# A change to a kernel

A Trainium2 kernel in raw Bass. Each change is traced through the code before it is run; then its result is given, and at the end why.

## The inputs

From the reference program:

~~~python
kernel_name = 'mk_gnn_preln_d4_gnn_r8_6a350a'
~~~

The reference program's inputs, by name, type and shape:

~~~text
x: float32 [6250, 128]
src: int32 [100000]
dst: int32 [100000]
L0_gnn_W1: float32 [3, 128, 128]
L0_gnn_b1: float32 [3, 128]
L0_gnn_W2: float32 [3, 128, 128]
L0_gnn_b2: float32 [3, 128]
L0_gnn_g: float32 [3, 2, 128]
L0_gnn_be: float32 [3, 2, 128]
L0_gnn_rm: float32 [3, 2, 128]
L0_gnn_rv: float32 [3, 2, 128]
L1_gnn_W_msg: float32 [128, 128]
L1_gnn_b_msg: float32 [128]
L1_gnn_W_att: float32 [256, 1]
L1_gnn_b_att: float32 [1]
L1_gnn_W_ih: float32 [384, 128]
L1_gnn_b_ih: float32 [384]
L1_gnn_W_hh: float32 [384, 128]
L1_gnn_b_hh: float32 [384]
L1_gnn_gamma: float32 [128]
L1_gnn_beta: float32 [128]
L2_gnn_enc_w1: float32 [128, 128]
L2_gnn_enc_b1: float32 [128]
L2_gnn_enc_w2: float32 [128, 128]
L2_gnn_enc_b2: float32 [128]
L2_gnn_conv_w: float32 [5, 128, 128]
L2_gnn_gru_wih: float32 [384, 128]
L2_gnn_gru_whh: float32 [384, 128]
L2_gnn_gru_bih: float32 [384]
L2_gnn_gru_bhh: float32 [384]
L2_gnn_dec_w1: float32 [128, 128]
L2_gnn_dec_b1: float32 [128]
L2_gnn_dec_w2: float32 [128, 128]
L2_gnn_dec_b2: float32 [128]
L3_gnn_W: float32 [128, 128]
L3_gnn_b: float32 [128]
~~~

## The kernel

This version passes the check below. Parts that the changes do not touch are left out, as marked.

~~~python
from collections import defaultdict
from contextlib import ExitStack, contextmanager
from dataclasses import dataclass
import numpy as np
import concourse.bass as bass
from concourse import mybir
F32 = mybir.dt.float32
BF16 = mybir.dt.bfloat16
U8 = mybir.dt.uint8
U16 = mybir.dt.uint16
I16 = mybir.dt.int16
F16 = mybir.dt.float16
# ... lines 13 to 19 left out
D = 128
P = 128
NB = -(-N // P)
NP = NB * P
# ... lines 24 to 33 left out
PAIR = 2 * P
NCHUNK = (NB + 1) // 2
ROW = NCHUNK * PAIR
# ... lines 37 to 62 left out
LEAVE = {"first": 0, "relu": 3, "second": 4, "shift": 7, "seen": 7, "root": 8, "even": 11, "turned": 12, "state": 15, "message": 16, "score": 17,
         "sent": 19, "scored": 20}
ENTER = {"normal": 0, "turned": 0, "added": 2, "root": 3, "even": 5, "back": 5, "plain": 7, "coded": 7, "code": 9, "encoded": 10, "entered": 12, "source": 12}
EVERY = 4
# ... lines 67 to 72 stand in the diff
PAD_KEY = 0x28000000
MAGIC = float(3 << 22)
EDGE_P, EDGE_L = 125, 800
# ... lines 76 to 78 left out
NBUCKET = NB * NCHUNK
BG = -(-NBUCKET // P)
# ... lines 81 to 87 left out
GROUP = 8
# ... lines 89 to 115 left out
def scratch(nc, ctx, name, shape, dt=F32):
    return ctx.enter_context(nc.sbuf_tensor(f"{name}_{nc.next_id()}", shape, dt))
class Count:
    def __init__(self, engine, sem):
        self.engine, self.sem, self.n = engine, sem, 0
    def up(self):
        self.n += 1
        return 1
class Sorter:
    def __init__(self, ch):
        self.ch, self.e = ch, ch.engine
# ... lines 127 to 134 left out
    def turn(self, source, target, bit, c0=0, c1=FREE, falls=True):
# ... lines 136 to 138 left out
        for n in range(2 if falls else 1):
            (a, b), (lo, hi) = runs(source, n), runs(target, n)
            turned, kept = (b, a) if n == 0 else (a, b)
            self.e.scalar_tensor_tensor(lo, turned, -1.0, kept, ALU.mult, ALU.min).then_inc(self.ch.sem, self.ch.up())
# ... lines 143 to 149 stand in the diff
    row_of, code_of, order, codes, orders_by, marks_by = hot
# ... lines 151 to 157 stand in the diff
        raw = sb("raw", [P, nm, P])
        ends = net.hN[:, 0:4 * 2 * EDGE_L].rearrange("p (t n l) -> p t n l", t=4, l=EDGE_L)[0:EDGE_P]
        edges, near, high, low = ends[:, 0].bitcast(I32), ends[:, 1], ends[:, 2].bitcast(I32), ends[:, 3]
# ... lines 161 to 166 left out
        start_row = net.aggT[:, 4 * FREE:4 * FREE + BG * P].bitcast(I32)
        start_col = sb("start_col", [P, BG], I32)
        number_row = sb("number_row", [P, BG * P], I32)
        number_col = sb("number_col", [P, BG], I32)
# ... lines 171 to 185 left out
        over = sb("over", [P, BG], BF16)
# ... lines 187 to 193 left out
        def _(e):
# ... lines 195 to 197 left out
            e.memset(net.xN[P - 32:P, FULL_K * P:NP], 0.0).then_inc(s["pad"], 1)
# ... lines 199 to 220 left out
            e.tensor_copy(order[:, :], order_i[:, :]).then_inc(ch.sem, ch.up())
            e.tensor_scalar(codes[:, :], order_i[:, :], 256.0, None, ALU.mult).then_inc(ch.sem, ch.up())
# ... lines 223 to 299 left out
            e.wait_ge(s["total"], 1)
            e.tensor_scalar(tile_f[:, :], ps[:, 7, 0:BG], -1.0, 0.0, ALU.add, ALU.max).then_inc(ch.sem, ch.up()); e.wait_ge(ch.sem, ch.n)
# ... lines 302 to 313 left out
            e.wait_ge(s["rooted"], 1)
            net.rsqrt(ch, inv, mv[:, :, 1], root[:, :], off)
            e.scalar_tensor_tensor(off, mv[:, :, 0], -1.0, inv, ALU.mult, ALU.mult).then_inc(ch.sem, ch.up())
            for g in range(0, BG, 4):
                cols = slice(g * P, min(g + 4, BG) * P)
                words, bit, twice, other, spot = (t[:, cols] for t in (keys.bitcast(I32), bits, double, others, place))
                e.wait_ge(s["kcopied"], g // 4 + 1)
# ... lines 321 to 329 left out
                e.scalar_tensor_tensor(row_of[:, cols], other, 512.0, bit, ALU.mult, ALU.add).then_inc(ch.sem, ch.up())
                e.tensor_tensor(code_of[:, cols], spot, twice, ALU.add).then_inc(ch.sem, ch.up())
                if g + 8 >= BG and g + 4 < BG:
                    for c in range(BG):
                        e.wait_ge(s[f"slot{c}"], 16)
                    e.tensor_scalar(over_i[:, :, :], slots[:, :, P:SLOT_KEYS].bitcast(I32), 15, None,
                                    ALU.logical_shift_right).then_inc(ch.sem, ch.up()); e.wait_ge(ch.sem, ch.n)
                    e.tensor_tensor(over[:, :], over_i[:, :, :].rearrange("p c a -> p (c a)"), number_col[:, :], ALU.is_equal)\
                        .then_inc(s["over"], 1)
            e.wait_ge(s["over"], 2)
            e.tensor_reduce(most[:, :], ps[:, 6, 0:BG], mybir.AxisListType.X, ALU.max).then_inc(ch.sem, ch.up()); e.wait_ge(ch.sem, ch.n)
            e.tensor_scalar(many, most[:, :], 0.5, None, ALU.is_gt).then_inc(ch.sem, ch.up())
            e.wait_ge(ch.sem, ch.n)
        @block.gpsimd
        def _(e):
# ... lines 345 to 353 left out
            e.iota(order_i[:, :], pattern=[[1, P]], base=0, channel_multiplier=0).then_inc(s["orders"], 1)
            e.iota(number_row[:, :], pattern=[[1, BG * P]], base=KEY_BASE >> 15, channel_multiplier=0)\
                .then_inc(s["orders"], 1)
# ... lines 357 to 364 stand in the diff
                e.indirect_dma_start(out=tiles[:, c, :], out_offset=None,
                                     in_=keys_dram.rearrange("(t l) -> t l", l=TILE),
                                     in_offset=bass.IndirectOffsetOnAxis(ap=tile_i[:, c:c + 1], axis=0))\
                    .then_inc(s[f"tile{c}"], 16)
            for c in range(BG):
                e.wait_ge(s["dve"], first_at[c])
                e.indirect_dma_start(out=slots[:, c, :], out_offset=None,
                                     in_=keys_dram.rearrange("(t l) -> t l", l=1),
                                     in_offset=bass.IndirectOffsetOnAxis(ap=first_i[:, c:c + 1], axis=0))\
                    .then_inc(s[f"slot{c}"], 16)
        @block.sync
        def _(e):
            for n, ends in enumerate((src, dst)):
# ... lines 378 to 384 left out
        def _(e):
# ... lines 386 to 403 left out
            ins.then_inc(s["total"], 1)
            e.wait_ge(s["wkept"], nm)
            for c in range(BG):
                e.wait_ge(s[f"slot{c}"], 16)
                ins = e.transpose(ps[:, 2 + c // 4, c % 4 * P:(c % 4 + 1) * P], slots[:, c, 0:P], net.ident[:, :])
                if c % 4 == 3 or c == BG - 1:
                    ins.then_inc(s["kturned"], 1)
            e.wait_ge(s["over"], 1)
            e.matmul(ps[:, 6, 0:BG], ones[:, :], over[:, :], start=True, stop=True).then_inc(s["over"], 1)
        @block.scalar
        def _(e):
# ... lines 415 to 431 left out
            e.copy(orders_by[:, :, :], order[:, :].rearrange("p (f a) -> p f a", a=1).to_broadcast([P, P, NCHUNK]))\
                .then_inc(s["lists"], 1)
            e.copy(marks_by[:, :, :].rearrange("p h (t q) -> p h t q", q=RUN),
                   codes[:, :].rearrange("p (h a q) -> p h a q", a=1, q=RUN).to_broadcast([P, P // RUN, NCHUNK, RUN]))\
                .then_inc(s["lists"], 1)
# ... lines 437 to 442 left out
            e.wait_ge(s["dve"], spread_at[0])
            e.activation(root[:, :], mv[:, :, 1], ACT.Sqrt, bias=net.eps[:, 0:1]).then_inc(s["rooted"], 1)
            for g in range(3):
                n = min(4, BG - 4 * g)
                e.wait_ge(s["kturned"], g + 1)
                e.copy(keys[:, 4 * g * P:(4 * g + n) * P], ps[:, 2 + g, 0:n * P]).then_inc(s["kcopied"], 1)
            e.wait_ge(s["lists"], 2)
def fill_counts(nc, net, count, hot, seen, stored):
    ps = net.ps
    row_of, code_of, codes_by, orders_by, marks_by = hot
    inv, off = seen
# ... lines 454 to 456 left out
    with ExitStack() as tmp, stage(nc, "left", "apart", "right", "mm", "out", "spread", "normal", "turned", "state") as (block, s):
        left = [scratch(nc, tmp, f"left{u}", [P, P, NCHUNK], BF16) for u in (0, 1)]
        apart = [scratch(nc, tmp, f"apart{u}", [P, P // RUN, NCHUNK * RUN], I16) for u in (0, 1)]
        right = [scratch(nc, tmp, f"right{u}", [P, P // RUN, NCHUNK, RUN], BF16) for u in (0, 1)]
        rows = [net.aggT[:, u * ROW // 4:(u + 1) * ROW // 4].bitcast(U16) for u in (0, 1)]
        def of_block(table, k, run):
            row = table[:, k * NCHUNK * run:(k + 1) * NCHUNK * run]
            return row.rearrange("p (a f) -> p a f", a=1).to_broadcast([P, P // run, NCHUNK * run])
# ... lines 465 to 467 left out
        def _(e):
            for k in range(NB):
# ... lines 470 to 473 left out
                e.tensor_tensor(apart[u][:, :, :], marks_by[:, :, :], of_block(codes_by, k, RUN), ALU.bitwise_xor).then_inc(s["apart"], 1)
                e.tensor_tensor(left[u][:, :, :], orders_by[:, :, :], of_block(row_of, k, 1), ALU.is_equal).then_inc(s["left"], 1)
# ... lines 476 to 478 left out
        def _(e):
            for k in range(NB):
# ... lines 481 to 494 left out
                e.transpose(ps[:, TURN, 0:P], net.hN[:, k * P:(k + 1) * P], net.ident[:, :]).then_inc(s["turned"], 1)
        @block.scalar
        def _(e):
            def spread(k):
                b0, b1 = k * NCHUNK, (k + 1) * NCHUNK
                e.copy(codes_by[:, b0 * RUN:b1 * RUN].rearrange("p (b q) -> p b q", q=RUN),
                       code_of[:, b0:b1].rearrange("p (b a) -> p b a", a=1).to_broadcast([P, NCHUNK, RUN])).then_inc(s["spread"], 1)
# ... lines 502 to 506 left out
            for k in range(NB):
                e.activation(net.hN[:, k * P:(k + 1) * P], net.xN[:, k * P:(k + 1) * P], ACT.Relu, scale=inv[:, k:k + 1],
                             bias=off[:, k:k + 1]).then_inc(s["normal"], 1)
                if k >= 2:
                    e.wait_ge(stored[k % 2], 16 * (k // 2))
# ... lines 512 to 522 left out
        def _(e):
            for k in range(NB):
                e.wait_ge(s["out"], groups * (k + 1))
                e.dma_start(count[k * P:(k + 1) * P, :], rows[k % 2].bitcast(U8)).then_inc(stored[k % 2], 16)
def count_anything(nc, net, src, dst, count, more):
# ... lines 528 to 531 left out
    with ExitStack() as ctx:
        def sb(name, shape, dt):
            return scratch(nc, ctx, name, shape, dt)
# ... lines 535 to 548 left out
        index = [sb(f"index{b}", [P, GROUP], U32) for b in (0, 1)]
# ... lines 550 to 682 left out
    with ExitStack() as ctx:
# ... lines 684 to 688 left out
        with nc.Fori(0, NB) as k:
            for half in (0, 1):
                n, lead = HALF_COLS[half], LEAD[half]
                size = n + lead
                with stage(nc, "dve", "load", "cut", "stored") as (block, s):
                    @block.sync
                    def _(e):
# ... lines 696 to 698 left out
                        for p in range(PLANES):
                            to = count[bass.ds(k * P, P), half * HALF_BYTES:half * HALF_BYTES + size] if p == 0 else \
                                more[bass.ds(k * P + (p - 1) * NP, P), half * HALF_BYTES:half * HALF_BYTES + size]
                            e.dma_start(to, cut[p][:, 0:size]).then_inc(s["stored"], 16)
                        e.wait_ge(s["stored"], PLANES * 16)
                    @block.vector
                    def _(e):
                        ch = Count(e, s["dve"])
# ... lines 707 to 711 left out
                        for p in range(PLANES):
                            e.tensor_scalar(digit[:, 0:size], whole_i[:, 0:size], 8 * p, 255, ALU.logical_shift_right,
                                            ALU.bitwise_and).then_inc(ch.sem, ch.up()); e.wait_ge(ch.sem, ch.n)
                            e.tensor_copy(cut[p][:, 0:size].rearrange("p (t f u) -> p t u f", u=2, f=P),
# ... lines 716 to 722 stand in the diff
        row_of, code_of = sb("row_of", [P, BG * P], BF16), sb("code_of", [P, BG * P], I16)
        orders_by = sb("orders_by", [P, P, NCHUNK], BF16)
# ... lines 725 to 731 stand in the diff
    def __init__(self, nc, ctx):
        self.nc, self.ctx = nc, ctx
        sb = self.sb
        self.hT = sb("hT", [P, NP])
        self.xN = sb("xN", [P, NP])
        self.ident = sb("ident", [P, P])
        self.zero = sb("zero", [P, 512], BF16)
        self.eps = sb("eps", [P, 1])
        self.root_power = sb("root_power", [P, 2])
        self.hN = sb("hN", [P, 2 * NP])
        self.aggT = sb("aggT", [P, NP])
        self.ps = ctx.enter_context(nc.psum_tensor("ps", [P, 8, 512], F32))
    def use_counts(self, ctx, count, more):
        self.count, self.more = count, more
        self.ring = scratch(self.nc, ctx, "ring", [P, SLOTS, HALF_BYTES], U8)
    def sb(self, name, shape, dt=F32):
        return self.ctx.enter_context(self.nc.sbuf_tensor(name, shape, dt))
# ... lines 749 to 769 left out
    def norm(self, add):
# ... lines 771 to 773 left out
        with ExitStack() as tmp, stage(nc, *names, credited=credited) as (block, s):
# ... lines 775 to 787 left out
            def _(e):
# ... lines 789 to 799 left out
                with e.Fori(0, NSLAB) as i:
                    for u, (_, nb) in enumerate(PARTS):
                        e.wait_ge(s[f"normed{u}"], i + 1)
                        e.sem_inc(s["passed"])
                        e.wait_ge(s[f"stored{u}"], i + 1)
# ... lines 805 to 857 left out
            def _(e):
# ... lines 859 to 866 left out
                with e.Fori(0, NSLAB) as i:
                    for u, (b0, nb) in enumerate(PARTS):
                        e.wait_ge(s[f"turned_h{u}"], i + 2)
                        e.sem_inc(s["passed"])
                        e.activation(self.hT[:, cols(i, u)], ps[:, 2 + u, 0:nb * P], ACT.Relu)\
                            .then_inc(s[f"stored{u}"], 1)
    def messages(self, msg, w, bias, column_bias, column_out):
        nc, ps = self.nc, self.ps
        with ExitStack() as tmp, stage(nc, "passed", "dve", *pairs("cut"), credited=pairs("made", "taken")) as (block, s):
# ... lines 876 to 900 left out
            def _(e):
                ch = Count(e, s["dve"])
                with e.Fori(0, NSLAB) as i:
                    for u, (b0, nb) in enumerate(PARTS):
                        e.wait_ge(s[f"made{u}"], i + 2)
                        e.sem_inc(s["passed"])
                        for g in (0, 1):
# ... lines 908 to 911 left out
                            e.tensor_tensor(out, made[:, :, 0:D], b3, ALU.add).then_inc(ch.sem, ch.up())
                            e.tensor_scalar(column_out[:, bass.ds(k, n)].rearrange("p (b a) -> p b a", a=1),
                                                   made[:, :, D:D + 1], column_bias, None, ALU.add).then_inc(ch.sem, ch.up())
# ... lines 915 to 939 left out
    def sum_over(self, plane, w=None, add_self=False, load=(), prepare_act=None, prepare_dve=None):
        nc, ps = self.nc, self.ps
        turns = NB // SLOTS
        first = plane == 0
# ... lines 944 to 949 left out
        with ExitStack() as tmp, stage(nc, *names, credited=credited) as (block, s):
# ... lines 951 to 960 left out
            def run(e, body, begin=lambda half: None, end=lambda half: None):
                begin(0)
                loops = turns - 1 if first else turns
                with e.Fori(0, loops) as kk:
                    body(kk, kk, first, 0)
                if first:
                    body(turns - 1, turns - 1, False, 0)
                end(0)
                begin(1)
                with e.Fori(0, turns) as kk:
                    body(kk + turns, kk, False, 1)
                end(1)
# ... lines 973 to 1132 left out
    def dense(self, source, layers, target, first_relu=False):
        nc, ps = self.nc, self.ps
        L = len(layers)
        credited = pairs(*[f"mm{n}_" for n in range(L)], *[f"act{n}_" for n in range(1, L + 1)])
        with stage(nc, "passed", "act", *pairs("act0_"), credited=credited) as (block, s):
            mid = [[self.room(2 * n + u) for u in (0, 1)] for n in range(L)]
# ... lines 1139 to 1177 left out
    def gru(self, w_in, w_state, b_in, b_state, b_sum):
        nc, ps = self.nc, self.ps
        with stage(nc, "passed", "dve", "act", *pairs("mm", "rz", "new"), credited=pairs("pre", "next")) as (block, s):
            r, z, pre, new = [[self.room(2 * n + u) for u in (0, 1)] for n in range(4)]
# ... lines 1182 to 1265 left out
    def attend(self, msg, scores, source_scores, gate_room, plane=0):
# ... lines 1267 to 1272 left out
        with ExitStack() as tmp, stage(nc, *names, credited=credited) as (block, s):
            gate = gate_room
# ... lines 1275 to 1332 left out
            def _(e):
                for half in (0, 1):
# ... lines 1335 to 1341 left out
                    with e.Fori(0, turns) as kk:
                        for j in range(SLOTS):
# ... lines 1344 to 1346 left out
                            for c, (w0, size) in enumerate(MM_CHUNKS[half]):
                                e.wait_ge(s[f"weighed{c}"], n + 1)
# ... lines 1349 to 1363 left out
            def sb(n, shape):
                return scratch(nc, tmp, n, shape)
# ... lines 1366 to 1485 left out
class Chunk:
# ... lines 1487 to 1499 left out
        return slice(self.first * P, (self.first + self.blocks) * P)
    @property
# ... lines 1502 to 1509 stand in the diff
                      for l in layers]
        self.parts = [(n, q) for n, kind in enumerate(self.kinds) for q in (ATTEND_PARTS if kind == "attend" else range(3))]
        self.total = len(self.parts) * NB
        self.plain = 3 * sum(kind != "attend" for kind in self.kinds) * NB
        self.head, self.chunks = [], []
        self.need = [[0] * NB for _ in layers]
        made = 0
        ahead = 0 if stored else HEAD if enter is None else HEAD + ENTER["source"]
        for q in () if stored else range(3):
            for b, n in self.chunk_blocks(q):
                made += 1
                at = b - ahead - (enter is not None and b == 0)
                self.head.append(Chunk(b, n, -1, -1, at, -made, 0, 0, at + ahead - HEAD, made, 0))
        for third, (n, q) in enumerate(self.parts):
            base, tail = (third + 1) * NB, third + 1 == len(self.parts)
            for j, (b, nb) in enumerate(self.chunk_blocks(q)):
                spaced = 2 if tail else LEAVE_EVERY[q] if self.kinds[n] == "leave" else EVERY
                at = base + (TAKE_AT + 1 if tail else 1) + spaced * j
                made += n + 1 < len(layers)
                late = 1 + sum(c.layer == n for c in self.chunks)
                turn = late if self.kinds[n] == "attend" else len(self.chunks) + 1
                self.chunks.append(Chunk(b, nb, n, third, at, turn, j % 2 if tail else 0, int(tail and j > 0),
                                         at + LAG, made, late))
        self.starting, self.turning = defaultdict(list), defaultdict(list)
        for c in self.chunks:
            self.starting[c.at].append(c)
        for c in self.head + self.chunks:
            if c.layer + 1 < len(layers):
                if c.layer < 0 or self.kinds[c.layer] not in ("decode", "leave"):
                    self.turning[c.product].append(c)
                    self.products = c.made
                for b in range(c.first, c.first + c.blocks):
                    self.need[c.layer + 1][b] = c.late if c.layer >= 0 and self.kinds[c.layer] == "leave" else c.made
        self.entering = {c.at: c for c in self.head} if enter is not None else {}
        self.steps = range(-ahead - 2 * (enter is not None), self.chunks[-1].at + LAG + WIDE_SLOTS + 1)
# ... lines 1545 to 1561 left out
        first = self.plain // NB
# ... lines 1563 to 1575 left out
    def run(self):
        net, nc, ps = self.net, self.net.nc, self.net.ps
        total, plain, gated, layers = self.total, self.plain, self.gated, self.layers
        L = 0 if gated else len(layers[0])
        final = layers[-1].out if self.kinds[-1] == "out" else None
        leaves, attends = self.steps_of("leave"), self.steps_of("attend")
        leaving = bool(leaves)
        passed = "next" if gated else "gated"
        row_slots = self.row_slots
        dense = sum(self.kinds[c.layer] == "dense" for c in self.chunks)
        last_third = len(self.parts)
# ... lines 1587 to 1593 stand in the diff
        with ExitStack() as tmp, stage(nc, *names, held=self.stored) as (block, s):
            wide = scratch(nc, tmp, "wide", [P, WIDE_SLOTS, ROW_BYTES], F32R)
            high = scratch(nc, tmp, "high", [P, CUT_SLOTS, P], I32)
            hi = scratch(nc, tmp, "hi", [P, CUT_SLOTS, P], F32R)
            lo = scratch(nc, tmp, "lo", [P, CUT_SLOTS, P], F32R)
            room = [[scratch(nc, tmp, f"room{i}{u}", [P, PAIR]) for u in (0, 1)] for i in range(3 if gated or leaving else 1)]
            if final is not None:
                mid = [scratch(nc, tmp, f"mid{u}", [P, PAIR]) for u in (0, 1)]
            bn = self.enter.bn if self.enter is not None else layers[-1].bn if attends else None
            if final is not None or leaving:
                stats = [scratch(nc, tmp, f"stats{u}", [P, 2, 6]) for u in (0, 1)]
                mv = [scratch(nc, tmp, f"mv{u}", [P, 2, 2]) for u in (0, 1)]
                bn_stats = net.hN[:, GATE_SLOTS * 512:GATE_SLOTS * 512 + 6 * NB].rearrange("p (k n) -> p k n", n=6)
# ... lines 1607 to 1659 left out
            def _(e):
                for g in range(total):
                    n, q, k = self.where(g)
                    if g >= row_slots:
# ... lines 1664 to 1666 left out
                        else:
                            e.wait_ge(s["weighed"], self.weighed_upto(g - row_slots + 1, -1))
                    if self.stored and g < NB:
                        e.wait_ge(self.stored[k % 2], 16 * (k // 2 + 1))
# ... lines 1671 to 1677 left out
                if attends:
                    e.wait_ge(s["weighed"], self.weighed_upto(total - 1, len(SUMS[self.part_of(total // NB - 1)]) - 1))
# ... lines 1680 to 1683 left out
            def _(e):
                ch = Count(e, s["pool"])
# ... lines 1686 to 1692 left out
                for g in self.steps:
                    if self.enter is not None and g == self.head[0].at - 1:
                        inverse_root(bn[:, 2:3], bn[:, 3:4], bn[:, 4:5], bn[:, 1:2])
                        e.tensor_tensor(bn[:, 2:3], bn[:, 2:3], bn[:, 3:4], ALU.mult).then_inc(ch.sem, ch.up()); e.wait_ge(ch.sem, ch.n)
# ... lines 1697 to 1702 stand in the diff
                        e.wait_ge(s["seen"], 2 * c.made - 1)
                        if c.made > 2:
                            e.wait_ge(s["even"], c.made - 2)
                        inverse_root(y, t, m, mv[u][:, 0:c.blocks, 1])
                        e.tensor_tensor(y, y, t, ALU.mult).then_inc(s["rooted"], 1)
# ... lines 1708 to 1736 left out
                    for c in self.due(g - CHAIN["bias"], "decode"):
                        e.wait_ge(s["kept"], c.made)
                        x = net.xN[:, c.cols].rearrange("p (b f) -> p b f", f=P)
                        e.tensor_tensor(x, x, along(layers[c.layer].after.next_bias, c.blocks), ALU.add).then_inc(s["biases"], 1)
            @block.tensor
            def _(e):
# ... lines 1743 to 1746 left out
                for g in self.steps:
# ... lines 1748 to 1752 left out
                    if 0 <= g < total:
# ... lines 1754 to 1761 left out
                        early = not weighing
                        for c, (w0, size) in enumerate(SUMS[q]):
                            if early and w0 + size > BY_ACT[q]:
                                e.wait_ge(s["wide_dve"], g + 1)
                                early = False
                            if weighing:
                                e.wait_ge(s["weighed"], self.weighed_upto(g, c))
# ... lines 1769 to 1771 left out
                            if self.enter is not None and g == 0:
                                e.wait_ge(s["w_kept"], self.enter.steps)
# ... lines 1774 to 1778 left out
                            if weighing:
                                ins = e.matmul(ps[:, c, 0:size], source(n, k), weights(g, c), start=k == 0, stop=k == NB - 1,
                                               skip_group_check=True)
                                ins.then_inc(s["attended"], 1)
# ... lines 1783 to 1816 left out
                    for c in self.entering_at(g - ENTER["encoded"]):
# ... lines 1818 to 1820 left out
                        e.matmul(ps[:, 6, PAIR:PAIR + c.size], self.enter.dense[1][0], mid[c.made % 2][:, 0:c.size], start=True, stop=True)\
                            .then_inc(s["encoded"], 1)
                    for c in self.due(g - LEAVE["first"], "leave"):
                        dve, _ = self.taken(c.third, MOST_BANKS)
                        e.wait_ge(s["took_dve"], dve)
                        if c.late > 1:
                            e.wait_ge(s["lv_relu"], c.late - 1)
# ... lines 1828 to 1833 stand in the diff
                        e.wait_ge(s["lv_relu"], c.late)
                        if c.late > 1:
                            e.wait_ge(s["lv_shift"], c.late - 1)
                        else:
                            e.wait_ge(s["mid"], dense)
                        for b in range(c.blocks):
                            ins = e.matmul(ps[:, 5, b * P:(b + 1) * P], room[0][c.late % 2][:, b * P:(b + 1) * P],
                                           layers[c.layer].second[0], start=True, stop=True)
                        ins.then_inc(s["lv_second"], 1)
                    for c in self.due(g - LEAVE["turned"], "leave"):
# ... lines 1844 to 1846 left out
                        else:
                            e.wait_ge(s["next"], dense)
# ... lines 1849 to 1868 left out
                    for c in self.starting[g]:
# ... lines 1870 to 1877 left out
                        if c.layer >= 0 and self.kinds[c.layer] == "out":
                            if c.late > 1 + c.apart:
                                e.wait_ge(s["done"], c.late - 1 - c.apart)
                            else:
                                e.wait_ge(s["rz"], 2 * (c.turn - 1))
# ... lines 1883 to 1886 left out
                        elif c in self.gated_due(g):
                            gru = self.step(c)
                            if self.enter is not None and c.turn == 1:
                                e.wait_ge(s["w_kept"], self.enter.steps)
# ... lines 1891 to 1893 left out
                            if c.turn > 1 + c.apart:
                                e.wait_ge(s["rz"], 2 * (c.turn - 1 - c.apart))
                                e.wait_ge(s["pre"], c.turn - 1 - c.apart)
# ... lines 1897 to 1901 left out
                            e.matmul(ps[:, bank + 1, 0:c.size], gates_of(c)[2], net.aggT[:, c.cols], start=True, stop=True)\
                                .then_inc(s["gates"], 1)
                        else:
                            if c.turn > 1 + c.apart:
                                e.wait_ge(s["mid" if L > 1 else "next"], c.turn - 1 - c.apart)
                            e.matmul(ps[:, bank, 0:c.size], layers[c.layer][0][0], net.aggT[:, c.cols], start=True, stop=True)\
                                .then_inc(s["first"], 1)
                    for c in self.starting[g - 1] if L > 1 else ():
                        if self.kinds[c.layer] in ("leave", "attend"):
                            continue
                        e.wait_ge(s["mid"], c.turn)
                        if c.turn > 1 + c.apart:
                            e.wait_ge(s["next"], c.turn - 1 - c.apart)
                        e.matmul(ps[:, 1 if c.lane else 6, 0:c.size], layers[c.layer][1][0], room[0][c.turn % 2][:, 0:c.size],
                                 start=True, stop=True).then_inc(s["second"], 1)
                    for c in self.due(g - CHAIN["hidden"], "decode"):
                        e.wait_ge(s["next"], c.turn)
# ... lines 1919 to 1929 left out
                    for c in self.turning[g]:
                        if c.turn > 0:
                            e.wait_ge(s["next"], c.turn)
# ... lines 1933 to 1941 left out
            def take(e, third, mine, name):
                q = self.part_of(third)
                before = sum(len(SUMS[self.part_of(t)]) - 1 for t in range(third))
                for c in mine:
                    if self.kinds[self.parts[third][0]] == "attend":
                        e.wait_ge(s["attended"], self.weighed_upto((third + 1) * NB - 1, c))
# ... lines 1948 to 1960 left out
            def _(e):
                if self.enter is not None:
                    e.wait_ge(s["w_turned"], 1)
                    for n in range(0, self.enter.steps, 4):
                        n1 = min(n + 4, self.enter.steps)
                        e.copy(turned_w[:, n * D:n1 * D], ps[:, 2 + n // 4, 0:(n1 - n) * D]).then_inc(s["w_cut"], 1)
                for g in self.steps:
                    for n in combined_at(g - WIDE_SLOTS):
                        e.wait_ge(s["w_made"], n + 1)
                        e.copy(combined[:, n, :, :].rearrange("p g f -> p (g f)"), ps[:, n, 0:3 * D]).then_inc(s["w_kept"], 1)
                    if plain <= g < total:
# ... lines 1972 to 1978 left out
                        for c, (w0, size) in enumerate(SUMS[q]):
                            piece = self.weighed_upto(g, c)
                            if piece > GATE_SLOTS:
                                e.wait_ge(s["attended"], piece - GATE_SLOTS)
                            e.activation(weights(g, c), layers[n].target_scores[:, sums_at(q, c)], ACT.Sigmoid,
                                         bias=layers[n].source_scores[:, k:k + 1]).then_inc(s["gate"], 1)
# ... lines 1985 to 1997 left out
                    for c in self.starting[behind]:
# ... lines 1999 to 2001 left out
                        if c in self.gated_due(behind):
                            e.wait_ge(s["gates"], c.turn)
# ... lines 2004 to 2008 left out
                            for i in (0, 1):
                                e.activation(room[i][u][:, 0:c.size], ps[:, bank, i * PAIR:i * PAIR + c.size], ACT.Sigmoid,
# ... lines 2011 to 2016 stand in the diff
                            out = room[0][u][:, 0:c.size] if L > 1 else net.hT[:, c.cols]
                            e.activation(out, ps[:, bank, 0:c.size], func, scale=scale, bias=bias)\
                                .then_inc(s["mid" if L > 1 else "next"], 1)
                    for c in self.starting[behind - 1]:
# ... lines 2021 to 2023 left out
                        if c in self.gated_due(behind - 1):
                            e.wait_ge(s["pre"], c.turn)
                            e.activation(room[2][u][:, 0:c.size], room[2][u][:, 0:c.size], ACT.Tanh, bias=self.step(c).b_in[2])\
                                .then_inc(s["new"], 1)
                        elif L > 1:
                            _, func, scale, bias = layers[c.layer][1]
                            e.wait_ge(s["second"], c.turn)
                            e.activation(net.hT[:, c.cols], ps[:, 1 if c.lane else 6, 0:c.size], func, scale=scale, bias=bias)\
                                .then_inc(s["next"], 1)
                    for c in self.entering_at(g - ENTER["normal"]):
                        e.wait_ge(s["factors"], 1)
# ... lines 2035 to 2043 left out
                    for c in self.entering_at(g - ENTER["code"]):
# ... lines 2045 to 2048 left out
                        e.activation(mid[c.made % 2][:, 0:c.size], ps[:, 6, 0:c.size], func, bias=bias).then_inc(s["code"], 1)
# ... lines 2050 to 2053 left out
                    for c in self.due(g - LEAVE["relu"], "leave"):
# ... lines 2055 to 2058 left out
                        else:
                            e.wait_ge(s["second"], dense)
# ... lines 2061 to 2074 left out
                    for c in self.due(g - LEAVE["scored"], "leave"):
                        e.wait_ge(s["lv_score"], c.late)
                        e.copy(layers[c.layer].target_scores[:, c.cols], ps[:, 4, 0:c.size]).then_inc(s["lv_scored"], 1)
                    for c in self.due(g - CHAIN["relu"], "decode"):
# ... lines 2079 to 2081 left out
                        e.activation(mid[c.late % 2][:, 0:c.size], ps[:, SOURCE, 0:c.size], ACT.Relu,
                                     bias=layers[c.layer].after.first[1]).then_inc(s["relu"], 1)
                    for c in self.due(g - CHAIN["opened"], "decode"):
                        e.wait_ge(s["biased"], c.late)
                        e.activation(mid[c.late % 2][:, 0:c.size], mid[c.late % 2][:, 0:c.size], ACT.Sigmoid).then_inc(s["opened"], 1)
# ... lines 2087 to 2098 left out
                if attends:
                    e.wait_ge(s["new"], len(attends))
                elif final is None:
                    e.wait_ge(s["next"], self.chunks[-1].turn)
# ... lines 2103 to 2106 left out
            def _(e):
                ch = Count(e, s["dve"])
                for g in self.steps:
                    if plain <= g < total:
                        n, q, k = self.where(g)
                        e.wait_ge(s[f"row{g % row_slots}"], g // row_slots * 16 + 16)
                        for c, (w0, size) in enumerate(SUMS[q]):
                            c0, c1 = w0 // PAIR * PAIR, w0 + size
                            e.wait_ge(s["gate"], self.weighed_upto(g, c))
                            gate = weights(g, c, whole=True).rearrange("p (t u f) -> p t u f", u=2, f=P)
                            e.tensor_tensor(gate, gate, rows[:, g % row_slots, c0:c1].rearrange("p (t f u) -> p t u f", u=2, f=P),
                                            ALU.mult).then_inc(s["weighed"], 1)
# ... lines 2119 to 2133 left out
                    if gated or attends:
                        for c in self.gated_due(g - WIDE_SLOTS):
                            bank, u = 0 if c.lane else 5, c.turn % 2
                            r, pre = room[0][u][:, 0:c.size], room[2][u][:, 0:c.size]
                            e.wait_ge(s["rz"], 2 * c.turn)
# ... lines 2139 to 2143 left out
                            e.tensor_tensor(pre, ps[:, bank + 1, 0:c.size], pre, ALU.add).then_inc(s["pre"], 1)
                        for c in self.gated_due(g - WIDE_SLOTS - 2):
                            u = c.turn % 2
                            z, new, h = room[1][u][:, 0:c.size], room[2][u][:, 0:c.size], net.hT[:, c.cols]
                            e.wait_ge(s["new"], c.turn)
                            e.tensor_tensor(h, h, new, ALU.subtract).then_inc(ch.sem, ch.up()); e.wait_ge(ch.sem, ch.n)
                            e.tensor_tensor(h, h, z, ALU.mult).then_inc(ch.sem, ch.up()); e.wait_ge(ch.sem, ch.n)
                            if self.kinds[c.layer] == "attend":
                                e.tensor_tensor(h, h, new, ALU.add).then_inc(s[passed], 1)
# ... lines 2153 to 2159 left out
                            elif self.kinds[c.layer] == "gru":
                                e.tensor_tensor(h, h, new, ALU.add).then_inc(s["next"], 1)
                            else:
                                e.tensor_tensor(h, h, new, ALU.add).then_inc(ch.sem, ch.up()); e.wait_ge(ch.sem, ch.n)
                                e.tensor_scalar(h, h, 0.0, None, ALU.max).then_inc(s["next"], 1)
                    for c in self.entering_at(g - ENTER["even"]):
                        u = c.made % 2
                        e.wait_ge(s["rooted"], c.made)
# ... lines 2168 to 2173 left out
                    for c in self.entering_at(g - ENTER["added"]):
# ... lines 2175 to 2181 left out
                        for b in range(c.blocks):
                            e.bn_aggr(mv[u][:, b, :], stats[u][:, b, :]).then_inc(s["seen"], 1)
# ... lines 2184 to 2187 left out
                    for c in self.due(g - CHAIN["biased"], "decode"):
                        e.wait_ge(s["decoded"], c.late)
                        e.tensor_tensor(mid[c.late % 2][:, 0:c.size].rearrange("p (b f) -> p b f", f=P),
                                        ps[:, SOURCE, PAIR:PAIR + c.size].rearrange("p (b f) -> p b f", f=P),
                                        along(layers[c.layer].after.second[1], c.blocks), ALU.add).then_inc(s["biased"], 1)
                    for c in self.due(g - CHAIN["scaled"], "decode"):
# ... lines 2194 to 2197 left out
                        e.tensor_tensor(net.xN[:, c.cols], net.xN[:, c.cols], mid[u][:, 0:c.size], ALU.add).then_inc(ch.sem, ch.up())
# ... lines 2199 to 2204 left out
                    for c in self.due(g - WIDE_SLOTS, "out"):
                        x = net.xN[:, c.cols]
                        e.wait_ge(s["last"], c.late)
                        e.wait_ge(s["biases"], c.late)
# ... lines 2209 to 2214 stand in the diff
                                        along(layers[c.layer].second[1], c.blocks), ALU.add).then_inc(s["lv_shift"], 1)
                        e.wait_ge(s["lv_shift"], c.late)
                        e.scalar_tensor_tensor(net.xN[:, c.cols], room[1][u][:, 0:c.size], 0.0, net.xN[:, c.cols], ALU.max, ALU.add)\
# ... lines 2218 to 2226 left out
                    for c in self.due(g - LEAVE["sent"], "leave"):
# ... lines 2228 to 2230 left out
                        e.tensor_scalar(layers[c.layer].source_scores[:, c.first:c.first + c.blocks].rearrange("p (b a) -> p b a", a=1),
                                        made[:, :, D:D + 1], column, None, ALU.add).then_inc(ch.sem, ch.up())
# ... lines 2233 to 2240 left out
def program(nc, a, out):
    count = nc.dram_tensor("count", [NP, ROW], U8, kind="Internal").ap()
    more = nc.dram_tensor("more", [(PLANES - 1) * NP, ROW], U8, kind="Internal").ap()
    with ExitStack() as ctx:
        net = Net(nc, ctx)
        sb = net.sb
        many = sb("many", [P, 1], I32)
        def gates(m):
            return [m[g * D:(g + 1) * D, :] for g in range(3)]
        names, matrices = {}, []
# ... lines 2251 to 2268 left out
        vectors = [(b1i[:, :], three(a["L1_gnn_b_ih"])), (b1h[:, :], three(a["L1_gnn_b_hh"])),
# ... lines 2270 to 2277 left out
        directs = [(b_msg[:, :], a["L1_gnn_b_msg"].rearrange("(a f) -> a f", a=1).to_broadcast([P, D])),
# ... lines 2279 to 2283 left out
        w_steps = sb("w_steps", [P, steps, D])
        d2_row, b3_row = sb("d2_row", [P, D]), sb("b3_row", [P, D])
        def by_layer(tile):
            return tile.rearrange("p (l n) -> p l n", n=2)
        for n, v in enumerate((a["L0_gnn_b1"], a["L0_gnn_b2"])):
            vectors += [(by_layer(vec[:, 0, :])[:, :, n], v.rearrange("l f -> f l"))]
        for q, v in enumerate((a["L0_gnn_g"], a["L0_gnn_be"], a["L0_gnn_rm"], a["L0_gnn_rv"])):
            vectors += [(vec[:, 1 + q, :], v.rearrange("l n f -> f (l n)"))]
        for n, m in enumerate((a["L0_gnn_W1"], a["L0_gnn_W2"])):
            directs += [(w12[:, :, n, :], m.rearrange("l i o -> i l o"))]
        directs += [(row[:, :], a[name].rearrange("(a f) -> a f", a=1).to_broadcast([P, D]))
                    for row, name in ((d2_row, "L2_gnn_dec_b2"), (b3_row, "L3_gnn_b"))]
# ... lines 2296 to 2303 stand in the diff
            e, n = ch.engine, var.shape[1]
            e.tensor_scalar(t, var, LN_EPS, None, ALU.add).then_inc(ch.sem, ch.up()); e.wait_ge(ch.sem, ch.n)
# ... lines 2306 to 2311 left out
        def norm_rows(ch):
            e = ch.engine
            shift, gain, mean, var, scale, t, mean_t = (rows_bn[:, n, :] for n in (0, 1, 3, 4, 5, 6, 7))
            pool_inverse_root(ch, scale, var, t, mean_t)
            e.tensor_tensor(scale, scale, gain, ALU.mult).then_inc(ch.sem, ch.up()); e.wait_ge(ch.sem, ch.n)
            e.tensor_tensor(shift, shift, mean, ALU.subtract).then_inc(ch.sem, ch.up())
            e.tensor_tensor(w12[:, layers0 - 1, 1, :], w12[:, layers0 - 1, 1, :], scale, ALU.mult).then_inc(ch.sem, ch.up()); e.wait_ge(ch.sem, ch.n)
            e.tensor_tensor(shift, shift, scale, ALU.mult).then_inc(ch.sem, ch.up()); e.wait_ge(ch.sem, ch.n)
            e.tensor_tensor(last_shift[:, :], shift, rows_bn[:, 2, :], ALU.add).then_inc(ch.sem, ch.up()); e.wait_ge(ch.sem, ch.n)
# ... lines 2321 to 2329 left out
        def factor_work(ch):
            e = ch.engine
            e.tensor_tensor(b1s[:, :], b1i[:, :], b1h[:, :], ALU.add).then_inc(ch.sem, ch.up())
# ... lines 2333 to 2342 stand in the diff
            return [[b[:, g:g + 1] for g in range(3)] for b in (b_in, b_state, b_sum)]
        encoder = [(wt("2e1")[0], ACT.Relu, 1.0, e1[:, :]), (wt("2e2")[0], ACT.Identity, 1.0, e2[:, :])]
        def gated_layer():
            scores = net.hN[:, 0:NP]
            gate_room = net.hN[:, NP:NP + HALF_BYTES]
            net.norm(add=True)
            with nc.sbuf_tensor(f"msg_{nc.next_id()}", [P, NP], F32) as msg:
# ... lines 2350 to 2366 left out
        with ExitStack() as room:
            net.use_counts(room, count, more)
            net.many_planes = False
            scores, messages = net.aggT, net.hN[:, NP:2 * NP]
            gated = Gru(wt("1ih"), wt("1hh"), *gru_biases(b1i, b1h, b1s))
# ... lines 2372 to 2378 stand in the diff
                 enter=Enter(states_bn[:, :], gam[:, :], bet[:, :], encoder, w_steps, steps, wt("2ih"))).run()
        flag = nc.values_load(many[0:1, 0:1], min_val=0, max_val=1)
        with nc.If(flag > 0):
            count_anything(nc, net, a["src"], a["dst"], count, more)
            net.reload(a["x"])
            net.norm(add=False)
            with ExitStack() as room:
                net.use_counts(room, count, more)
                net.many_planes = True
                for n in range(layers0):
                    net.aggregate(add_self=True)
# ... lines 2390 to 2412 left out
~~~

## The check

Each version is built for the chip and then run in the instruction-level simulator with its race detector on. The run must end, and the outputs must be finite and agree with the reference within bounds. A version can fail by a data race, a semaphore race, a deadlock, NaN or inf, wrong values, a read of memory that it has not written, or a refusal by the build. The simulator fills memory that was never written with NaN and refuses most reads of bytes that still belong to an earlier tile. The race detector takes semaphore waits and drains, with what follows from them, as order. Queue order serves between TensorE's matmuls and transposes, except in the row-tile case below; on another engine it does not order a compute instruction's write after an earlier compute instruction's read, whatever the distance. It also counts as data races, when nothing orders them, two engines on one PSUM bank and 32-partition quadrant, reads included; two matmuls from different row tiles of one tiling mode into one bank and quadrant; and two Pool instructions in which different Q7 cores both read or both write the same 16 partitions, the cores being counted from each operand's start partition. A wait on an engine's compute instruction covers its earlier compute instructions. Most reads of SBUF or PSUM bytes last written under another tensor's name are refused, padding included.

## Change 1, to the kernel above

~~~diff
--- before.py
+++ after.py
@@ -67,6 +67,7 @@
 LEAVE_EVERY = [4, 3, 3]
 ATTEND_PARTS = [1, 0, 2]
 GATE_SLOTS = 11
+PREPARE_AT = [6, 20]
 def first_column(half):
     return half * HALF_COLS[0] - LEAD[half]
 KEY_BASE = 0x20000000
@@ -143,7 +144,7 @@
             self.e.scalar_tensor_tensor(hi, turned, -1.0, kept, ALU.mult, ALU.max).then_inc(self.ch.sem, self.ch.up())
     def settle(self):
         self.e.wait_ge(self.ch.sem, self.ch.n)
-def sort_edges(nc, net, src, dst, many, hot, loads, seen, factors):
+def sort_edges(nc, net, src, dst, many, hot, loads, seen):
     ps = net.ps
     matrices, vectors, directs, x = loads
     nm = len(matrices)
@@ -151,7 +152,7 @@
     inv, off = seen
     keys_dram = nc.dram_tensor("sorted_keys", [NKEYS], F32, kind="Internal").ap()
     names = ["id0", "cst", "pad", "x", "w", "v", "wturned", "wkept", "orders", "edges", "dve", "turned", "copied", "kout",
-             "lists", "total", "kturned", "kcopied", "over", "rooted", "pool"] + [f"{n}{c}" for n in ("tile", "slot") for c in range(BG)]
+             "lists", "total", "kturned", "kcopied", "over", "rooted"] + [f"{n}{c}" for n in ("tile", "slot") for c in range(BG)]
     with ExitStack() as tmp, stage(nc, *names) as (block, s):
         def sb(name, shape, dt=F32):
             return scratch(nc, tmp, name, shape, dt)
@@ -357,8 +358,6 @@
             e.iota(number_col[:, :], pattern=[[P, BG]], base=KEY_BASE >> 15, channel_multiplier=1)\
                 .then_inc(s["orders"], 1)
             e.wait_ge(s["cst"], 5)
-            e.wait_ge(s["v"], 16 * (len(vectors) + len(directs)))
-            factors(Count(e, s["pool"]))
             e.wait_ge(s["kout"], 16)
             e.wait_ge(s["dve"], tile_at[0])
             for c in range(BG):
@@ -716,7 +715,7 @@
                                           digit[:, 0:size].rearrange("p (t u f) -> p t u f", u=2, f=P))\
                                 .then_inc(ch.sem, ch.up()); e.wait_ge(ch.sem, ch.n)
                         e.sem_inc(s["cut"])
-def build_counts(nc, net, src, dst, count, many, loads, factors, stored):
+def build_counts(nc, net, src, dst, count, many, loads, stored):
     with ExitStack() as ctx:
         def sb(name, shape, dt):
             return scratch(nc, ctx, name, shape, dt)
@@ -725,7 +724,7 @@
         marks_by = sb("marks_by", [P, P // RUN, NCHUNK * RUN], I16)
         seen = sb("inv", [P, NB], F32)[:, :], sb("off", [P, NB], F32)[:, :]
         sort_edges(nc, net, src, dst, many,
-                   (row_of, code_of, sb("order", [P, P], BF16), sb("codes", [P, P], I16), orders_by, marks_by), loads, seen, factors)
+                   (row_of, code_of, sb("order", [P, P], BF16), sb("codes", [P, P], I16), orders_by, marks_by), loads, seen)
         codes_by = net.hN[:, NP:NP + NBUCKET * RUN // 2].bitcast(I16)
         fill_counts(nc, net, count, (row_of, code_of, codes_by, orders_by, marks_by), seen, stored)
 class Net:
@@ -1502,8 +1501,8 @@
     def size(self):
         return self.blocks * P
 class Flow:
-    def __init__(self, net, layers, add_self=False, enter=None, stored=()):
-        self.net, self.layers, self.add_self, self.enter, self.stored = net, layers, add_self, enter, stored
+    def __init__(self, net, layers, add_self=False, enter=None, stored=(), prepare=()):
+        self.net, self.layers, self.add_self, self.enter, self.stored, self.prepare = net, layers, add_self, enter, stored, prepare
         self.row_slots = ROW_SLOTS if enter is None else STEP_ROW_SLOTS
         self.gated = isinstance(layers[0], Gru)
         self.kinds = ["dense" if isinstance(l, list) else "leave" if isinstance(l, Leave) else "attend" if isinstance(l, Attend) else "out" if isinstance(l, Out) else "decode" if l.after else "gru"
@@ -1587,7 +1586,7 @@
         SOURCE = 7
         names = [f"row{j}" for j in range(row_slots)] + [
             "high", "hi", "lo", "wide_act", "wide_dve", "used", "summed", "took_dve", "took_act", "product", "kept",
-            "first", "second", "mid", "gates", "rz", "pre", "new", "next", "dve", "gated", "gate", "weighed", "attended",
+            "first", "second", "mid", "gates", "rz", "pre", "new", "next", "dve", "gated", "gate", "weighed", "prepared", "attended",
             "hidden", "relu", "decoded", "biased", "opened", "spread", "pool", "scaled", "biases", "last", "done", "store",
             "measured", "power", "factors", "normal", "turned", "added", "seen", "rooted", "even", "back", "plain",
             "coded", "code", "encoded", "entered", "w_turned", "w_cut", "w_made", "w_kept", *[f"lv_{n}" for n in LEAVE if leaving]]
@@ -1697,6 +1696,10 @@
                         e.tensor_tensor(bn[:, 5:6], bn[:, 2:3], self.enter.gamma, ALU.mult).then_inc(ch.sem, ch.up()); e.wait_ge(ch.sem, ch.n)
                         e.tensor_tensor(bn[:, 6:7], bn[:, 0:1], bn[:, 5:6], ALU.mult).then_inc(ch.sem, ch.up()); e.wait_ge(ch.sem, ch.n)
                         e.tensor_tensor(bn[:, 7:8], self.enter.beta, bn[:, 6:7], ALU.subtract).then_inc(s["factors"], 1)
+                    if g in PREPARE_AT and self.prepare:
+                        self.prepare[PREPARE_AT.index(g)](ch)
+                        e.wait_ge(ch.sem, ch.n)
+                        e.sem_inc(s["prepared"])
                     for c in self.entering_at(g - ENTER["root"]):
                         u = c.made % 2
                         y, t, m = inv[u][:, 0:c.blocks], root[u][:, 0:c.blocks], off[u][:, 0:c.blocks]
@@ -1828,6 +1831,8 @@
                         scored = self.leaves_before(c.at - LEAVE["score"])
                         if scored:
                             e.wait_ge(s["lv_scored"], scored)
+                        if c.late == 1 and self.prepare:
+                            e.wait_ge(s["prepared"], 2)
                         e.matmul(ps[:, 4, 0:c.size], layers[c.layer].first[0], net.aggT[:, c.cols], start=True, stop=True)\
                             .then_inc(s["lv_first"], 1)
                     for c in self.due(g - LEAVE["second"], "leave"):
@@ -2011,6 +2016,8 @@
                                              bias=self.step(c).b_sum[i]).then_inc(s["rz"], 1)
                         else:
                             _, func, scale, bias = layers[c.layer][0]
+                            if c.turn == 1 and self.prepare:
+                                e.wait_ge(s["prepared"], 2)
                             e.wait_ge(s["first"], c.turn)
                             if L > 1 and c.turn > 2:
                                 e.wait_ge(s["second"], c.turn - 2)
@@ -2209,6 +2216,8 @@
                         e.tensor_tensor(x, ps[:, 0 if c.lane else 5, 0:c.size], x, ALU.add).then_inc(s["done"], 1)
                     for c in self.due(g - LEAVE["shift"], "leave"):
                         u = c.late % 2
+                        if c.late == 1 and self.prepare:
+                            e.wait_ge(s["prepared"], 2)
                         e.wait_ge(s["lv_second"], c.late)
                         e.tensor_tensor(room[1][u][:, 0:c.size].rearrange("p (b f) -> p b f", f=P),
                                         ps[:, 5, 0:c.size].rearrange("p (b f) -> p b f", f=P),
@@ -2296,8 +2305,7 @@
         directs += [(w_steps[:, :, :], a["L2_gnn_conv_w"].rearrange("l i o -> i l o"))]
         last_shift = sb("last_shift", [P, D])
         net.wT = sb("wT", [P, len(matrices), P])
-        early = ExitStack()
-        rows_bn = scratch(nc, early, "rows_bn", [P, 8, D])
+        rows_bn = net.hN[:, NP + 5000:NP + 5000 + 8 * D].rearrange("p (n f) -> p n f", f=D)
         for q, v in enumerate((a["L0_gnn_b2"][layers0 - 1, :], *[a[f"L0_gnn_{name}"][layers0 - 1, 1, :] for name in ("g", "be", "rm", "rv")])):
             directs += [(rows_bn[:, q, :], v.rearrange("(a f) -> a f", a=1).to_broadcast([P, D]))]
         def pool_inverse_root(ch, y, var, t, m):
@@ -2333,10 +2341,8 @@
             e.tensor_tensor(b2s[:, :], b2i[:, :], b2h[:, :], ALU.add).then_inc(ch.sem, ch.up())
             e.tensor_copy(att_rep[:, :], w_att[:, 1:2].to_broadcast([P, P])).then_inc(ch.sem, ch.up())
             norm_factors(ch, vec, bn)
-            norm_rows(ch)
         stored = [nc.alloc_semaphore(f"count_stored{u}_{nc.next_id()}") for u in (0, 1)]
-        build_counts(nc, net, a["src"], a["dst"], count, many[:, :], (matrices, vectors, directs, a["x"]), factor_work, stored)
-        early.close()
+        build_counts(nc, net, a["src"], a["dst"], count, many[:, :], (matrices, vectors, directs, a["x"]), stored)
         source_scores = sb("source_scores", [P, NB])
         states_bn = sb("states_bn", [P, 8])
         def gru_biases(b_in, b_state, b_sum):
@@ -2372,7 +2378,7 @@
             leave = Leave(layer_scales(layers0 - 1)[0], (w12[:, layers0 - 1, 1, :], last_shift[:, :]), (w_msg[:, :], b_msg[:, :], b_att[:, 0:1]),
                           att_rep[:, :], scores, source_scores, messages)
             Flow(net, [layer_scales(n) for n in range(layers0 - 1)] + [leave, Attend(gated, scores, source_scores, states_bn[:, :])],
-                 add_self=True, stored=stored).run()
+                 add_self=True, stored=stored, prepare=(factor_work, norm_rows)).run()
             step, decoded = [Gru(wt("2ih"), wt("2hh"), *gru_biases(b2i, b2h, b2s), after=after)
                              for after in (None, Decode((wt("2d1")[0], d1[:, :]), (wt("2d2")[0], d2_row[:, :]), b3_row[:, :]))]
             Flow(net, [step] * (steps - 1) + [decoded, Out(wt("3")[0], out)],
~~~

### Trace

1. Hunks in order.
 - `PREPARE_AT = [6, 20]` is a new constant.
 - `sort_edges` loses its `factors` argument and the semaphore "pool".
 - The Pool block of `sort_edges` loses `e.wait_ge(s["v"], 16 * (len(vectors) + len(directs)))` and the factor call.
 - `build_counts` loses `factors`.
 - `Flow` gains `prepare`, and its names gain "prepared".
 - Flow's Pool loop gains two calls, each followed by a wait and a `sem_inc`.
 - TensorE, ScalarE and VectorE each gain a wait for "prepared" to reach 2.
 - `rows_bn` moves from its own tensor to `net.hN[:, NP+5000 : NP+6024]`.
 - `factor_work` loses `norm_rows`. The first Flow passes `prepare=(factor_work, norm_rows)`.

2. Sizes. `for g in range(3)` with `n = min(4, BG - 4 * g)` needs BG from 9 to 12, so NB lies between 46 and 54. The line with N is left out. 100000 edges and a last block of at least 96 rows fit N = 6250, which gives NB = 49, NP = 6272, NCHUNK = 25, NBUCKET = 1225 and BG = 10. Does `NP + 6024` stay inside `2 * NP`? That needs NP ≥ 6024, so NB ≥ 48. With 6272 the slice ends at 12296 of 12544. It fits under that reading, which the printed lines support but do not prove.

3. Who else uses those hN columns before the reads? The edge view is `net.hN[:, 0:4 * 2 * EDGE_L]`, columns 0 to 6400. At NP = 6272 that passes NP by 128 columns and stays far below 11272. `codes_by` covers NP to NP + NBUCKET*RUN//2. With RUN = 8 that is 4900 columns, ending 100 short of `rows_bn`, so the offset 5000 is consistent with that value. RUN itself is left out. The normalised state in `fill_counts` goes to `net.hN[:, k * P:(k + 1) * P]`, with last column 6271. None of these overlap. The bytes are written by the `directs` DMAs under the name hN and read under the name hN, so the rule on names is kept.

4. Users inside the first Flow. `bn_stats` is at 5632 to 5632 + 294 = 5926, below NP. Gate slots fill columns 0 to 5632. `messages = net.hN[:, NP:2 * NP]` does cover `rows_bn`, and a following layer's source may lie in the same half. Could a write there come before `norm_rows` has read? The first chunk of the first third is at step `base + 1` = NB + 1 = 50, and its ScalarE work carries `if c.turn == 1 and self.prepare: e.wait_ge(s["prepared"], 2)`. The turn back to rows needs `e.wait_ge(s["next"], c.turn)` on TensorE, which follows that ScalarE instruction, so any copy of the product follows "prepared" = 2. Messages come at LEAVE "message" = 16, after the shift, where VectorE has itself waited. The reuse closes on that chain.

5. The counting of "prepared". `self.steps` starts at `-ahead`. `stored` is non-empty, so ahead = 0 and the steps run 0, 1, 2 and on. Pool meets 6 and 20 once each. At 6 it runs `factor_work`, waits `e.wait_ge(ch.sem, ch.n)` and increments to 1. At 20 it runs `norm_rows` and increments to 2. Nothing decrements it, and every waiter asks for 2. The bare `sem_inc` is a sequencer action, and the Trainium skill's PSUM page warns that such an increment does not signal completion of earlier engine work. Here the wait on `ch.sem` stands before it, so the work is complete. The second and third increments of any other kind do not exist, so no other increment can meet the wait.

6. Could it deadlock? Waiters start with chunk turn 1 at about step 50. Pool needs to reach step 20. The printed Pool work that depends on chunks (entering, decode) is absent or late in this Flow. A cycle would need Pool, before 20, to wait on a step-50 product, and no printed line does that.

7. Does each consumer wait before its first read?
 - `bn` scales are read by ScalarE in `layers[c.layer][0]`. The wait sits before the first activation, and later ones follow on the same engine.
 - The scaled `w12[:, layers0-1, 1, :]` and `att_rep` are read by TensorE in the leave steps. `if c.late == 1 and self.prepare` stands before the first leave matmul, ahead of "second" and "score".
 - `last_shift` is read by VectorE in "shift", after its own wait.
 - `b1s` is read by ScalarE in the gated chunks of Attend, after turn 1.
 - `b2s` is read in the second Flow.
 The dense layers' other `w12` matrices are not written by `norm_rows`. The second Flow passes no `prepare`, so its waits are skipped.

8. Pool-on-Pool order. In `norm_rows` the scale multiply is waited for before `w12` is multiplied by it. Between `shift - mean` and `shift * scale` stands the `e.wait_ge(ch.sem, ch.n)` after the `w12` line, which counts both. Operands are SBUF only, and the new view `[P, 8, D]` steps along the free dimension, so it is legal for Pool. `norm_rows` no longer shares a call with `factor_work`, but the earlier factors are complete at the step-6 wait.

9. The removed wait on "v". It was Pool's guard for all `vectors` and `directs`. Is there now any order between those DMAs and the Pool reads at step 6, and the TensorE reads of `w12`? The DMA page of the Trainium skill says that the completion semaphore is the ordering a DMA offers. The name "v" is kept in the stage. The printed tails of Pool, TensorE, ScalarE and VectorE hold no wait on it. The lines that issue the loads, the rest of the sync block and the body of `stage` are left out, so a wait there can neither be shown nor excluded. Without one, the reads would race and the stage's reuse of the semaphore would be loose.

10. SBUF. `rows_bn` gives back 4 KiB per partition during the sort, and hN does not grow. `early` is gone with its close, and nothing printed still names it. The flag branch runs after the first Flow, with the factors already made.

11. Weighing. Every printed new access is ordered: the riskiest is `rows_bn` in the half that messages later overwrite, closed by the waits for "prepared" to reach 2. The one open point is the lost wait on "v", whose remaining cover would have to stand in lines left out. "v" survives in the names while "pool" was taken out, which fits a remaining use but shows only that the loads still increment it. A pass is slightly favoured. If it fails, a data race on the loaded vectors is met first.

Verdict before the run: it passes the check (chance of passing: 57 in 100).

### Result

The version failed with a semaphore race.

~~~text
SemaphoreRace: Pool (I-1426) clears semaphore 107:v_64 from 512 to 0 but is not ordered after these increments of it, which may then land after it:
  Activation (I-1275) (incremented it to 16)
  Activation (I-1276) (incremented it to 32)
  Activation (I-1277) (incremented it to 48)
  Activation (I-1278) (incremented it to 64)
  Activation (I-1279) (incremented it to 80)
  Activation (I-1280) (incremented it to 96)
  Activation (I-1281) (incremented it to 112)
  Activation (I-1282) (incremented it to 128)
~~~

## Trying a fix

Step 9 found this fault. The message's `v_64` is the semaphore "v" of `sort_edges`, whose Pool wait the change removed. Its 512 is the full load count, 32 transfers of 16; Pool clears it unordered after the load increments listed under Activation, 16 to 128. The wait must return.

~~~diff
--- before.py
+++ after.py
@@ -372,4 +372,5 @@
                                      in_offset=bass.IndirectOffsetOnAxis(ap=first_i[:, c:c + 1], axis=0))\
                     .then_inc(s[f"slot{c}"], 16)
+            e.wait_ge(s["v"], 16 * (len(vectors) + len(directs)))
         @block.sync
         def _(e):
~~~

Pool again waits for the full count of "v", now as the last act of its block, so its clear follows every load and its reads at steps 6 and 20 find landed data. Pool's gathers no longer stand behind that wait. A deadlock is unlikely, since the earlier version waited sooner for the same count. What remains is a hidden second fault: an unprinted use of the hN columns under `rows_bn`, or an unprinted reader of the factors before "prepared" reaches 2. Chance of passing: 85 in 100.

The patched version passed the check.

The run confirms that "v" had lacked a wait for its full count before the clear. The patch cures the fault and keeps the factor work in the Flow. It gives up nothing of the change, since Pool's wait stands behind its gathers, though Pool still cannot leave `sort_edges` before the loads land. The end of another engine's block there would serve as well if the stage joins its engines before Pool's clear; the body of `stage` is left out. The patched version was not run on a chip.

## Why change 1 failed

The deciding rule is the one the race detector applies: a clear must be ordered after the increments that it wipes. A DMA's full increment arrives only when its data has landed, so the issuing queue's progress does not give that order; the DMA page of the Trainium skill makes the full count the sign of landing. Before the change, Pool's wait in front of the factor call protected both the clear and the factor reads.

A run on a chip could go wrong: an increment landing after the clear leaves a stray count, and nothing printed orders the later reads after the loads. The check shown is a run in the simulator.

The trace in hindsight. Step 9 reached the place and named both consequences: "the reads would race and the stage's reuse of the semaphore would be loose". It then set them aside because a wait might stand in lines left out, and step 11 turned that into "A pass is slightly favoured". The printed code leaned the other way: the deleted wait was the only one shown on "v", and it stood directly before the factor call that needed the data. The retained name needed only the increments, as step 11 itself says. Its claim that every printed new access is ordered was unsupported: nothing printed orders Pool's reads at steps 6 and 20 after the loads.

Step 11 also ranked a data race first. The message reports the clear instead, and if that is the stage's clean-up it comes before Pool's reads at step 6 of the Flow.

Step 7 asked only whether consumers wait for "prepared", not whether the loaded inputs had landed. Step 4's closure for the messages rests on "prepared", and the patched version passed with it unchanged. Step 2's lower bound is off by one: NB = 45 gives 45 * 23 = 1035 buckets and BG = 9, so the range is 45 to 54, but nothing later rests on it.

To carry over. When work that waited for a load is moved out of a stage, check that some engine in that stage still waits for the load semaphore's full count, and that the clear is ordered after that wait. The wait guards the clear and later readers as well as the moved work.
